# A change to a kernel

A Trainium2 kernel in raw Bass. Each change is traced through the code before it is run; then its result is given, and at the end why.

## The inputs

From the reference program:

~~~python
kernel_name = 'mk_adj_preln_d4_adj_512_2d96b9'
~~~

The reference program's inputs, by name, type and shape:

~~~text
x: float32 [3327, 512]
adj: int32 [3327, 3327]
L0_gnn_W_self: float32 [512, 512]
L0_gnn_b_self: float32 [512]
L0_gnn_W_nb: float32 [512, 512]
L0_gnn_b_nb: float32 [512]
L0_gnn_W_comb: float32 [1024, 512]
L0_gnn_b_comb: float32 [512]
L1_gnn_W: float32 [8, 512, 64]
L1_gnn_a: float32 [8, 128]
L2_gnn_W: float32 [4, 128, 128]
L2_gnn_a: float32 [4, 256]
L3_gnn_W: float32 [512, 512]
L3_gnn_a1: float32 [512]
L3_gnn_a2: float32 [512]
~~~

## The kernel

This version passes the check below. Parts that the changes do not touch are left out, as marked.

~~~python
import concourse.bass as bass
from concourse import mybir
from contextlib import ExitStack
N, D, P = 3327, 512, 128
NT = 26
NEG = -9000000000000000.0
HEADS = [1, 8, 4, 1]
FP32 = mybir.dt.float32
I32 = mybir.dt.int32
ALU = mybir.AluOpType
ACT = mybir.ActivationFunctionType
AX = mybir.AxisListType
class Turns:
    def __init__(self, nc, ctx, name):
        self.sems = {(e, n): ctx.enter_context(nc.semaphore(f"{name}_{e}{n}")) for e in ENGINES for n in (1, 16)}
        self.items = []
        self.last = None
    def turn(self, engine, fn, amount=1):
        item = {"engine": engine, "fn": fn, "amount": amount, "wait": None, "to": None}
        if self.last is not None:
            n = self.last["amount"]
            self.last["to"] = item["wait"] = self.sems[engine, n]
        self.items.append(item)
        self.last = item
    def dma(self, fn):
        self.turn("sync", fn, 16)
# ... lines 27 to 36 left out
        after = {"engine": "sync", "fn": None, "amount": 1, "wait": None, "to": None}
# ... lines 38 to 49 left out
                e.wait_ge(item["wait"], 16 if item["wait"] is self.sems[name, 16] else 1)
                e.sem_clear(item["wait"])
# ... lines 52 to 57 left out
ENGINES = ["sync", "tensor", "vector", "scalar", "gpsimd"]
def rsqrt_steps(y, var, hv, t, wide=False):
    guess = float(0x5F3759DF - (1 << 30) - (1 << 22))
    yield lambda e: e.tensor_scalar(hv, var, 1e-5, -0.5, ALU.add, ALU.mult)
    yield lambda e: e.tensor_scalar(y.bitcast(I32), hv.bitcast(I32), -0.5, guess, ALU.mult, ALU.add)
    for _ in range(3):
        if wide:
            yield lambda e: e.tensor_tensor(t, y, y, ALU.mult)
            yield lambda e: e.tensor_tensor(t, t, hv, ALU.mult)
            yield lambda e: e.scalar_tensor_tensor(y, t, 1.5, y, ALU.add, ALU.mult)
        else:
            yield lambda e: e.tensor_scalar(t, hv, y, y, ALU.mult, ALU.mult)
            yield lambda e: e.tensor_scalar(y, t, 1.5, y, ALU.add, ALU.mult)
def chain_dense(T, nc, g, dr):
    f = g["f"]
    ident, ps, ps2, ps3 = g["ident"], g["ps"], g["ps2"], g["ps3"]
    WE = g["WE"]
    hT = f(0, 4 * N).rearrange("p (k n) -> p k n", n=N)
    WH = f(13312, 26 * D).rearrange("p (t o) -> p t o", o=D)
    base = 13312 * 2
    DB, U = f(base, N), f(base + 3328, N)
    ADJ = f(base + 6656, N).bitcast(I32)
    V = f(base + 9984, N)
    PT = f(base + 13312, NT * P).rearrange("p (t i) -> p t i", i=P)
# ... lines 82 to 85 left out
    XT, YT, VT, H, HT, BI = (f(b2 + D * k, D) for k in range(6))
    W = f(b2 + 3328, 4 * D).rearrange("p (k o) -> p k o", k=4)
    W2 = f(b2 + 3328 + 4 * D, 4 * D).rearrange("p (k o) -> p k o", k=4)
    st = g["small"]
    WDB = f(x0, 4 * P).rearrange("p (k i) -> p k i", i=P)
    def at(e, i):
        return bass.ds(nc.s_assert_within(i * P - ((i + 7) >> 5), 0, N - P, skip_runtime_bounds_check_because="i < 26"), P)
    def add_layer(l, to):
        T.dma(lambda e, i: e.dma_start(XT, (dr["x"] if l <= 1 else dr["XS"][l - 2])[at(e, i), :]))
        if l == 0:
            return
        T.dma(lambda e, i: e.dma_start(YT, dr["Y"][at(e, i), :]))
        if l == 1:
            T.dma(lambda e, i: e.dma_start(VT, dr["V"][at(e, i), :]))
            T.turn("vector", lambda e, i: e.tensor_tensor(YT, YT, VT, ALU.add))
            T.turn("vector", lambda e, i: e.tensor_scalar(YT, YT, 0.0, None, ALU.max))
        if l == 3:
            T.turn("vector", lambda e, i: e.tensor_scalar(VT, YT, 0.0, None, ALU.min))
            T.turn("scalar", lambda e, i: e.activation(VT, VT, ACT.Exp))
            T.turn("vector", lambda e, i: e.tensor_scalar(YT, YT, 0.0, -1.0, ALU.max, ALU.add))
            T.turn("vector", lambda e, i: e.tensor_tensor(YT, YT, VT, ALU.add))
        T.turn("vector", lambda e, i: e.tensor_tensor(XT, XT, YT, ALU.add))
        T.dma(lambda e, i: e.dma_start(to[at(e, i), :], XT))
    for l in range(4):
        NH, F = HEADS[l], D // HEADS[l]
# ... lines 111 to 116 left out
        def nodes(l=l, NH=NH):
# ... lines 118 to 124 left out
            def tr(e, i):
                for k in range(4):
                    last = e.transpose(ps[:, k * P:(k + 1) * P], H[:, k * P:(k + 1) * P], ident)
                return last
            T.turn("tensor", tr)
            T.turn("vector", lambda e, i: e.tensor_copy(HT, ps))
            for k in range(4):
                T.dma(lambda e, i, k=k: e.dma_start(dr["HT"][k, :, at(e, i)], HT[:, k * P:(k + 1) * P]))
            def product(w, n, to):
                def mm(e, i):
                    for k in range(4):
                        last = e.matmul(ps[:, 0:n], HT[:, k * P:(k + 1) * P], w(k), start=k == 0, stop=k == 3)
                    return last
                T.turn("tensor", mm)
            product(lambda k: W[:, k, :], D, None)
            T.turn("vector", lambda e, i: e.tensor_copy(YT, ps))
            T.dma(lambda e, i: e.dma_start(dr["WH"][at(e, i), :], YT))
            if l == 0:
                product(lambda k: W2[:, k, :], D, None)
                T.turn("vector", lambda e, i: e.tensor_tensor(YT, ps, BI, ALU.add))
                T.dma(lambda e, i: e.dma_start(dr["V"][at(e, i), :], YT))
            else:
# ... lines 147 to 154 left out
        for h in range(NH):
            if l:
                T.turn("vector", lambda e, i, l=l, h=h: e.tensor_copy(
                    WDB, WE[:, l - 1, :, h:h + 1].broadcast_to([P, 4, P])))
                for j in range(0, N, D):
                    n = min(D, N - j)
                    def db(e, i, j=j, n=n):
                        for k in range(4):
                            last = e.matmul(ps[:, 0:n], WDB[:, k, :], hT[:, k, j:j + n], start=k == 0, stop=k == 3)
                        return last
                    T.turn("tensor", db)
                    T.turn("vector", lambda e, i, j=j, n=n: e.tensor_copy(DB[:, j:j + n], ps[:, 0:n]))
            def rows(l=l, h=h, F=F):
                T.dma(lambda e, i: e.dma_start(ADJ, dr["adj"][at(e, i), :]))
                if l == 0:
                    T.turn("vector", lambda e, i: e.tensor_scalar(U, ADJ, 0.0, None, ALU.is_gt))
                    T.turn("vector", lambda e, i: e.tensor_reduce(st[:, 10:11], U, AX.X, ALU.add))
                    T.turn("vector", lambda e, i: e.tensor_scalar(st[:, 10:11], st[:, 10:11], 1.0, None, ALU.max))
                else:
                    T.dma(lambda e, i: e.dma_start(st[:, 15:16], dr["S"][at(e, i), h:h + 1], allow_slow_non_contiguous=True))
                    T.turn("vector", lambda e, i: e.tensor_scalar(U, DB, st[:, 15:16], None, ALU.add))
                    T.turn("vector", lambda e, i: e.scalar_tensor_tensor(U, U, 0.2, U, ALU.mult, ALU.max))
                    if l < 3:
                        T.turn("vector", lambda e, i: e.scalar_tensor_tensor(U, ADJ, 0.0, U, ALU.is_gt, ALU.mult))
                        T.turn("vector", lambda e, i: e.tensor_scalar(V, ADJ, 0.0, NEG, ALU.is_le, ALU.mult))
                    else:
                        T.turn("vector", lambda e, i: e.scalar_tensor_tensor(U, ADJ, 0.0, U, ALU.not_equal, ALU.mult))
                        T.turn("vector", lambda e, i: e.tensor_scalar(V, ADJ, 0.0, NEG, ALU.is_equal, ALU.mult))
                    T.turn("vector", lambda e, i: e.tensor_tensor(U, U, V, ALU.add))
                    T.turn("vector", lambda e, i: e.tensor_reduce(st[:, 11:12], U, AX.X, ALU.max))
                    T.turn("vector", lambda e, i: e.tensor_scalar(st[:, 11:12], st[:, 11:12], -1.0, None, ALU.mult))
                    T.turn("scalar", lambda e, i: e.activation(U, U, ACT.Exp, bias=st[:, 11:12], accum_out=st[:, 10:11]))
                T.turn("vector", lambda e, i: e.reciprocal(st[:, 12:13], st[:, 10:11]))
                for c in range(0, NT, 4):
                    js = [(j, min(P, N - j * P)) for j in range(c, min(c + 4, NT))]
                    def tr(e, i, js=js, c=c):
                        for j, n in js:
                            last = e.transpose(ps[0:n, (j - c) * P:(j - c + 1) * P], U[:, j * P:j * P + n], ident)
                        return last
                    T.turn("tensor", tr)
                    full = [j for j, n in js if n == P]
# ... lines 196 to 200 left out
                def mm(e, i):
                    for j in range(NT):
                        n = min(P, N - j * P)
                        last = e.matmul(ps2[:, 0:F], PT[0:n, j, :], WH[0:n, j, h * F:(h + 1) * F],
                                        start=j == 0, stop=j == NT - 1)
                    return last
                T.turn("tensor", mm)
                T.turn("vector", lambda e, i: e.tensor_scalar(V[:, 0:F], ps2[:, 0:F], st[:, 12:13], None, ALU.mult))
# ... lines 209 to 215 left out
NC = 5
NK = 16
SEG = 416
NSEG = 8
HALF = 256
ROW = 2 * HALF + 8
WIDE = 2 * HALF + 16
FAR = 4096.0
class Queues:
    def __init__(self, nc, ctx):
        self.nc, self.ctx = nc, ctx
        self.sem = {e: ctx.enter_context(nc.semaphore(f"q_{e}")) for e in ENGINES[1:]}
        self.count = dict.fromkeys(self.sem, 0)
        self.slots = {}
        self.marks = {}
        self.items = {e: [] for e in ENGINES}
    def op(self, engine, fn, key=None):
        if key is not None:
            self.count[engine] += 1
            assert key not in self.marks, key
            self.marks[key] = (self.sem[engine], self.count[engine])
        self.items[engine].append((fn, self.sem[engine] if key is not None else None, 1))
    def dma(self, engine, fn, slot, key):
        if slot not in self.slots:
            self.slots[slot] = [self.ctx.enter_context(self.nc.semaphore(f"d_{slot}")), 0]
        s = self.slots[slot]
        s[1] += 16
        self.marks[key] = (s[0], s[1])
        self.items[engine].append((fn, s[0], 16))
    def wait(self, engine, *keys):
        for key in keys:
            self.items[engine].append((None, key, 0))
    def emit(self, e, name):
        met = {}
        for fn, x, n in self.items[name]:
            if fn is None:
                sem, value = self.marks[x]
                if met.get(id(sem), 0) < value:
                    met[id(sem)] = value
                    e.wait_ge(sem, value)
            else:
                last = fn(e)
                if x is not None:
                    last.then_inc(x, n)
class Thread:
    def __init__(self, a=0.0, b=1.0):
        self.a, self.b = a, b
        self.ops = []
    def __call__(self, fn, *after, key=None, dep=True):
        self.ops.append((fn, after, key, dep))
def merged(Q, *threads):
    threads = [t for t in threads if t.ops]
    at = sorted((t.a + (t.b - t.a) * (n + 0.5) / len(t.ops), k, n) for k, t in enumerate(threads) for n in range(len(t.ops)))
    if Q.count["vector"]:
        Q.wait("vector", merged.last)
    last = {}
    for _, k, n in at:
        fn, after, key, dep = threads[k].ops[n]
        if dep and n:
            Q.wait("vector", last[k])
        Q.wait("vector", *after)
        last[k] = ("v", Q.count["vector"])
        Q.op("vector", fn, last[k])
        if key is not None:
            Q.marks[key] = Q.marks[last[k]]
        merged.last = last[k]
def sparse(Q, nc, g, dr):
    f, psum = g["f"], g["psum"]
    ident, WE = g["ident"], g["WE"]
    V, S, T, G, SP = "vector", "scalar", "tensor", "gpsimd", "sync"
    HALFROW = NSEG * SEG // 2
    NG = 4
    at = [0]
    def take(n, shape=None, dt=None):
        v = f(at[0], n)
        at[0] += n
        if dt is not None:
            v = v.bitcast(dt)
        return v if shape is None else v.rearrange(shape[0], **shape[1])
    X = take(NT * D, ("p (t o) -> p t o", dict(o=D)))
    SbW, STbW = take(NT * 160), take(NT * 160)
    Sb, STb = (v.bitcast(U8).rearrange("p (t e) -> p t e", t=NT) for v in (SbW, STbW))
    K1 = take(NT * 20, ("p (t c k) -> p t c k", dict(c=NC, k=NK)), U8)
    WLF = [take(4 * WIDE) for _ in range(2)]
    W0 = [w[:, 0:4 * D].rearrange("p (k o) -> p k o", k=4) for w in WLF]
    WL = [w.rearrange("p (k a o) -> p k a o", k=4, a=2) for w in WLF]
    IDX = take(NT * 6, ("p (t c) -> p t c", dict(c=6)), U32)
    SM = take(2 * NT * 16, ("p (a t h) -> p a t h", dict(a=2, h=16)))
    R = take(NT * 18, ("p (t c) -> p t c", dict(c=18)))
    NEGM = take(NT * NK, ("p (t k) -> p t k", dict(k=NK)))
    DEG, END, FL, RDEG, HS = take(NT), take(NT), take(NT), take(NT), take(4 * NT, ("p (k t) -> p k t", dict(k=4)))
    UPPER = take(P)
# ... lines 308 to 311 left out
    H = take(D)
    HT = [take(D, ("p (k i) -> p k i", dict(k=4))) for _ in range(2)]
    WO = [take(WIDE) for _ in range(2)]
    shared = at[0]
    ADJ = [take(N + 1) for _ in range(2)]
    S1, S2 = (take(4 * D, ("p (k o) -> p k o", dict(k=4))) for _ in range(2))
    PA, PB = (v[:, NT * 160 - 4 * D:].rearrange("p (k o) -> p k o", k=4) for v in (SbW, STbW))
    FREE = (NT * 160 - 4 * D) // 160
    AB = WO[1][:, 0:D]
    IO = take(HALFROW // 2, None, FP16)
    MARK = [take(HALFROW, None, FP16) for _ in range(2)]
    CAND, CAND2 = take(64), take(64)
    VO = take(D)
# ... lines 325 to 329 left out
    RS, NM, HV, TT = take(NT), take(NT), take(NT), take(NT)
    assert at[0] <= g["arena_words"], at[0]
    at[0] = shared
    GB = [take(NC * WIDE, ("p (c o) -> p c o", dict(c=NC))) for _ in range(NG)]
    ST32 = take(640)
    SEL = [g["sel"][:, k, :] for k in range(3)] + [take(640)]
    DK = take(NC * NK * 8)
    EM = take(NK * 8)
    U5 = take(NC * 8, ("p (c h) -> p c h", dict(c=NC)))
    Y = take(D)
    VT = [take(D) for _ in range(2)]
# ... lines 341 to 348 left out
    def rows(t):
        return min(P, N - t * P)
    def parts(t):
        return [(0, P)] if t < NT - 1 else [(0, 112), (112, rows(t))]
    def pool(fn, key, *after):
        if pool.last:
            Q.wait(G, pool.last)
        Q.wait(G, *after)
        Q.op(G, fn, key)
        pool.last = key
    pool.last = None
    def iota(out, pattern, base, mult, key):
        pool(lambda e: e.iota(out, pattern=pattern, base=base, channel_multiplier=mult,
                              allow_small_or_imprecise_dtypes=True), key)
    def pieces(engine, dst, src, t, slot, key):
        keys = []
        for q, (a, b) in enumerate(parts(t)):
            Q.dma(engine, lambda e, a=a, b=b: e.dma_start(dst(a, b), src(a, b)), f"{slot}_{q}", (*key, q))
            keys.append((*key, q))
        return keys
    def done(key, t):
        return [(*key, q) for q in range(len(parts(t)))]
    def load_adj(t):
        if t >= 2:
            Q.wait(SP, ("mark", t - 2))
        if t == NT - 1:
            Q.wait(SP, "adjpad")
        buf = ADJ[t % 2].bitcast(I32)
        pieces(SP, lambda a, b: buf[a:b, 0:N], lambda a, b: dr["adj"][t * P + a:t * P + b, :], t, f"adj{t % 2}", ("adj", t))
    def weights(l, key):
        slot, which = (l + 1) % 2, l + 1
        Q.wait(SP, ("pwout", which), *([("pwout", 0), ("pwout", 1)] if l < 3 else []))
        src = dr["PW"][which].rearrange("p (k a o) -> p k a o", k=4, a=2)
        for a in range(2):
            Q.dma(SP, lambda e, a=a: e.dma_start(WL[slot][:, :, a, 0:HALF], src[:, :, a, :]), f"wl{slot}{a}", (*key, a))
    def natural(x):
        return x.rearrange("(k p) o -> p k o", p=P)
    def prep_load(fn, slot, key, *after, engine=G):
        Q.wait(engine, *after)
        Q.dma(engine, fn, slot, key)
    def prep_loads(which):
        w, b = (("W_nb", "b_nb"), ("W_self", "b_self"))[which]
        half = D * (1 - which)
        engine = G if which else SP
        prep_load(lambda e: e.dma_start(PA, natural(dr[w])), f"pa{which}", ("pal", which), *([("ptr", 0, 3)] if which else []), engine=engine)
        prep_load(lambda e: e.dma_start(PB, natural(dr["W_comb"][half:half + D, :])), f"pb{which}", ("pbl", which),
                  *([("pbias", 0)] if which else []), engine=engine)
        prep_load(lambda e: e.dma_start(g["bcol"], dr[b].rearrange("(k p) -> p k", p=P), allow_slow_non_contiguous=True),
                  f"pbc{which}", ("pbc", which), *([("pbias", 0)] if which else []), engine=engine)
# ... lines 398 to 424 left out
    def late_loads():
        Q.dma(SP, lambda e: e.dma_start(X[:, 13:25, :], dr["x"][13 * P:25 * P, :].rearrange("(t p) o -> p t o", p=P)), "xb", "xb")
        Q.wait(SP, "xpad")
        pieces(SP, lambda a, b: X[a:b, NT - 1, :], lambda a, b: dr["x"][(NT - 1) * P + a:(NT - 1) * P + b, :], NT - 1, "xc", ("xc",))
    def first_norm(t0, t1, key, *after):
        v = Thread()
        for t in range(t0, t1):
            v(lambda e, t=t: e.bn_stats(ST6[:, t, :], X[:, t, :]), *(after if t == t0 else []), dep=False)
        for t in range(t0, t1):
            v(lambda e, t=t: e.bn_aggr(MV[:, t, :], ST6[:, t, :]), dep=t == t0)
        for fn in rsqrt_steps(RS[:, t0:t1], MV[:, t0:t1, 1], HV[:, t0:t1], TT[:, t0:t1], True):
            v(fn)
        v(lambda e: e.scalar_tensor_tensor(NM[:, t0:t1], MV[:, t0:t1, 0], -1.0, RS[:, t0:t1], ALU.mult, ALU.mult), key=key)
        return v
    def prep_bank(key, fn, after, out):
        bank = p_prep[len(prep_bank.keys) % 2]
        if len(prep_bank.keys) >= 2:
            Q.wait(T, prep_bank.keys[-2])
        Q.wait(T, *after)
        for c in range(4):
            Q.op(T, lambda e, c=c: fn(e, bank, c), key if c == 3 else None)
        Q.wait(S, key, *out[2])
        Q.op(S, lambda e: e.activation(out[1], bank, ACT.Copy), out[0])
        prep_bank.keys.append(out[0])
    prep_bank.keys = []
    def prep_transposed(name, src, dst, loaded, free):
        for k in range(4):
            prep_bank(("ptr", name, k),
                      lambda e, bank, c, k=k: e.transpose(bank[:, c * P:(c + 1) * P], src[:, c, k * P:(k + 1) * P], ident),
                      [loaded, "ident"], (("pc", name, k), dst[:, k, :], free))
    def prep_product(which, k):
        prep_bank(("pm", which, k),
                  lambda e, bank, c: e.matmul(bank, S1[:, c, k * P:(k + 1) * P], PB[:, c, :], start=c == 0, stop=c == 3),
                  [("pc", which, 3), ("pbl", which)], (("pw", which, k), W0[which][:, k, :], []))
        if k == 3:
            Q.marks["w", 10 * which] = Q.marks["pw", which, 3]
    def prep_bias(which):
        Q.wait(T, ("pbc", which), ("pbl", which))
        for c in range(4):
            Q.op(T, lambda e, c=c: e.matmul(p_bias[0:1, :], g["bcol"][:, c:c + 1], PB[:, c, :], start=which == 0 and c == 0,
                                            stop=False), ("pbias", which) if c == 3 else None)
        if which:
            Q.wait(T, "bcomb", "ones")
            Q.op(T, lambda e: e.matmul(p_bias[0:1, :], g["ones"][0:1, 0:1], g["brow"][0:1, 1, :], start=False, stop=True), "pbsum")
            Q.wait(S, "pbsum")
            Q.op(S, lambda e: e.activation(g["brow"][0:1, 0, :], p_bias[0:1, :], ACT.Copy), "bias")
    def prep_out(which):
        src = W0[which] if which < 2 else S1
        prep_load(lambda e: e.dma_start(dr["PW"][which], src.rearrange("p k o -> p (k o)")), f"pw{which}", ("pwout", which),
                  *([("pw", which, 3)] if which < 2 else []))
    def prep_scores(l, s, *ready):
        NH, F = HEADS[l], D // HEADS[l]
        if l < 3:
            src = dr[f"a{l}"][:, s * F:(s + 1) * F].rearrange("(q h) o -> q h o", q=1)
        else:
            src = dr[f"a3{s}"].rearrange("(q h o) -> q h o", q=1, h=1)
        prep_load(lambda e: e.dma_start(AB.rearrange("p (h o) -> p h o", h=NH), src.broadcast_to([P, NH, F])), "ab", ("ab", l, s))
        pool(lambda e: e.tensor_tensor(S2, S1, AB.unsqueeze(1).broadcast_to([P, 4, D]), ALU.mult), ("pmul", l, s),
             ("ab", l, s), *ready)
    def prep_reduce(l, s):
        v = Thread()
        NH, F = HEADS[l], D // HEADS[l]
        v(lambda e: e.tensor_reduce(WE[:, l - 1, :, 8 - 8 * s:8 - 8 * s + NH], S2.rearrange("p k (h o) -> p k h o", o=F), AX.X, ALU.add),
          ("pmul", l, s), "we0", key=("pred", l, s))
        return v
    def prep_later():
        prep_out(0)
# ... lines 492 to 494 left out
        for h in range(8):
            prep_load(lambda e, h=h: e.dma_start(S1[:, :, h * 64:(h + 1) * 64], natural(dr["W1"][h])), f"s1_{h}", ("s1", h),
                      ("pm", 1, 3))
        prep_scores(1, 0, *[("s1", h) for h in range(8)], ("pm", 1, 3))
        prep_out(2)
        Q.wait(G, ("pmul", 1, 0))
        prep_scores(1, 1, ("pred", 1, 0))
        raw = S2[:, 0, :].rearrange("p (h o) -> p h o", h=4)
        prep_load(lambda e: e.dma_start(raw, dr["W2"].rearrange("h p o -> p h o")), "w2", "w2", ("pred", 1, 1))
        parts4 = [[(0, 1), (1, -1), (2, -1), (3, -1)], [(1, 1), (0, 1), (3, -1), (2, 1)],
                  [(2, 1), (3, 1), (0, 1), (1, -1)], [(3, 1), (2, -1), (1, 1), (0, 1)]]
        for q in range(4):
            for b in range(4):
                c, sign = parts4[q][b]
                dst = S1[:, b, :].rearrange("p (h q o) -> p h q o", h=4, q=4)[:, :, q, :]
                pool(lambda e, dst=dst, c=c, sign=sign: e.tensor_scalar(dst, raw[:, :, c * 32:(c + 1) * 32], float(sign), None, ALU.mult),
                     ("ham", q, b), "w2", ("pwout", 2))
        Q.wait(G, ("ham", 3, 3))
        prep_out(3)
        prep_scores(2, 0)
        Q.wait(G, ("pmul", 2, 0))
        prep_scores(2, 1, ("pred", 2, 0))
        prep_load(lambda e: e.dma_start(S2, natural(dr["W3"])), "w3", "w3", ("pred", 2, 1))
        prep_scores(3, 0, ("pc", 3, 3))
        prep_out(4)
        Q.wait(G, ("pmul", 3, 0))
        prep_scores(3, 1, ("pred", 3, 0))
    def node_h(t, m, scale, bias, *after):
        n = rows(t)
        Q.wait(S, *after)
        if m:
            Q.wait(S, ("tr", m - 1))
        Q.op(S, lambda e: e.activation(H[0:n, :], X[0:n, t, :], ACT.Relu, bias=bias[0:n, :], scale=scale[0:n, :]), ("h", m))
    def node_tr(t, m):
        n = rows(t)
        Q.wait(T, ("h", m))
        if m:
            Q.wait(T, ("ht", m - 1))
        for k in range(4):
            Q.op(T, lambda e, k=k: e.transpose(p_t[:, k * P:k * P + n], H[0:n, k * P:(k + 1) * P], ident[0:n, 0:n]),
                 ("tr", m) if k == 3 else None)
# ... lines 536 to 546 left out
            Q.op(S, lambda e: e.activation(ht[:, :, 0:n], p_t.rearrange("p (k i) -> p k i", k=4)[:, :, 0:n], ACT.Copy),
                 ("ht", m))
    def mark(t):
        Q.wait(S, *done(("adj", t), t), ("mark0", t % 2))
        if t >= 2:
            Q.wait(S, ("scan", t - 2))
        Q.op(S, lambda e: e.activation(MARK[t % 2][:, 0:N], ADJ[t % 2].bitcast(I32)[:, 0:N], ACT.Sign), ("mark", t))
    def scan(t):
        v = Thread()
        mk = MARK[t % 2]
        v(lambda e: e.tensor_tensor(mk.rearrange("p (a n) -> p a n", a=2), mk.rearrange("p (a n) -> p a n", a=2),
                                    IO.unsqueeze(1).broadcast_to([P, 2, HALFROW]), ALU.mult), ("mark", t), "io")
        for s in range(NSEG):
            v(lambda e, s=s: e.max(CAND[:, s * 8:s * 8 + 8], mk[:, s * SEG:(s + 1) * SEG]), dep=s == 0,
              key=("scan", t) if s == NSEG - 1 else None)
        r = R[:, t, :]
        v(lambda e: e.tensor_scalar(CAND2[:, 32:64], CAND[:, 32:64], 0.0, float(HALFROW), ALU.is_gt, ALU.mult))
        v(lambda e: e.tensor_reduce(FL[:, t:t + 1], CAND.rearrange("p (s k) -> p s k", k=8)[:, :, 7], AX.X, ALU.max), dep=False)
        v(lambda e: e.tensor_tensor(CAND[:, 32:64], CAND[:, 32:64], CAND2[:, 32:64], ALU.add))
        v(lambda e: e.max(r[:, 0:8], CAND))
        v(lambda e: e.match_replace(CAND2, r[:, 0:8], CAND, 0.0))
        v(lambda e: e.max(r[:, 8:16], CAND2))
        v(lambda e: e.tensor_scalar(tmp16, r[:, 0:16], 0.0, 0.0, ALU.is_gt, ALU.add, accum_out=DEG[:, t:t + 1]))
        v(lambda e: e.tensor_scalar(tmp16[:, 0:1], DEG[:, t:t + 1], 0.0, float(N + 1), ALU.is_equal, ALU.mult))
        v(lambda e: e.tensor_scalar(DEG[:, t:t + 1], DEG[:, t:t + 1], 1.0, None, ALU.max), key=("deg", t))
        v(lambda e: e.tensor_tensor(r[:, 0:1], r[:, 0:1], tmp16[:, 0:1], ALU.add), dep=False)
        v(lambda e: e.tensor_copy(r[:, 17:18], ROWID), "rowid", dep=False)
        v(lambda e: e.tensor_scalar(NEGM[:, t, :], K16, DEG[:, t:t + 1], -1e30, ALU.is_ge, ALU.mult), "k16",
          key=("r", t))
        return v
    def off(t):
        Q.wait(T, ("deg", t), "upper")
        if t:
            Q.wait(T, ("end", t - 1))
        Q.op(T, lambda e: e.matmul(p_small[:, 0:1], UPPER, DEG[:, t:t + 1], start=True, stop=True), ("off", t))
    def lists(t):
        v = Thread()
        r = R[:, t, :]
        v(lambda e: e.tensor_copy(r[:, 16:17], p_small[:, 0:1]), ("off", t), ("r", t))
        v(lambda e: e.tensor_tensor(END[:, t:t + 1], DEG[:, t:t + 1], p_small[:, 0:1], ALU.add), key=("end", t), dep=False)
        v(lambda e: e.tensor_scalar(A640, E640, r[:, 16:17], None, ALU.is_ge), "e640")
        v(lambda e: e.scalar_tensor_tensor(STF, E640, END[:, t:t + 1], A640, ALU.is_lt, ALU.mult),
          *([("stb", t - 1), ("edges", t - 1)] if t else []), key=("stf", t))
        pe = p_list.rearrange("p (c k) -> p c k", k=18)
        v(lambda e: e.tensor_tensor(kk, EC, pe[:, :, 16], ALU.subtract), ("edges", t), "ec")
        v(lambda e: e.tensor_tensor(K1[:, t, :, :], K16.unsqueeze(1).broadcast_to([P, NC, NK]),
                                    kk.unsqueeze(2).broadcast_to([P, NC, NK]), ALU.is_equal))
        v(lambda e: e.tensor_tensor(Sb[:, t, :].rearrange("p (c i) -> p c i", c=NC), I128.unsqueeze(1).broadcast_to([P, NC, P]),
                                    pe[:, :, 17:18].broadcast_to([P, NC, P]), ALU.is_equal), "i128",
          *([("pm", 1, 3), ("pbias", 1)] if t >= FREE else []), dep=False)
        v(lambda e: e.tensor_tensor(tmp80, K1[:, t, :, :], pe[:, :, 0:NK], ALU.mult), key=("sb", t))
        v(lambda e: e.tensor_reduce(colf, tmp80, AX.X, ALU.add))
        v(lambda e: e.tensor_scalar(z5, colf, 0.0, FAR, ALU.is_equal, ALU.mult))
        v(lambda e: e.scalar_tensor_tensor(IDX[:, t, 0:NC], colf, -1.0, z5, ALU.add, ALU.add), key=("idx", t))
        return v
    def edges(t):
        Q.wait(T, ("stf", t))
        if t:
            Q.wait(T, ("sb", t - 1))
        for c in range(NC):
            Q.op(T, lambda e, c=c: e.matmul(p_list[:, c * 18:(c + 1) * 18], STF[:, c * P:(c + 1) * P], R[:, t, :], start=True, stop=True),
                 ("edges", t) if c == NC - 1 else None)
    def stb(t):
        Q.wait(S, ("stf", t), *([("pm", 1, 3), ("pbias", 1)] if t >= FREE else []))
        Q.op(S, lambda e: e.activation(STb[:, t, :], STF, ACT.Copy), ("stb", t))
    def own(t, which, part):
        n = rows(t)
        key = ("pa", "pb")[which]
        dst = p_own[which]
        if part == 0:
            Q.wait(T, ("ht", t), ("w", 10 * which), "bias", "ones")
            if t:
                Q.wait(T, (("wo", "vo")[which], t - 1))
        for k in (2 * part, 2 * part + 1):
            last = k == 3 and which == 0
            Q.op(T, lambda e, k=k, last=last: e.matmul(dst[0:n, :], HT[t % 2][:, k, 0:n], W0[which][:, k, :], start=k == 0,
                                                       stop=last), (key, t) if last else None)
        if which and part:
            Q.op(T, lambda e: e.matmul(dst[0:n, :], g["ones"][0:1, 0:n], g["brow"][0:1, 0, :], start=False, stop=True), (key, t))
            Q.marks["proj", t] = Q.marks[key, t]
    def own_out(t, which):
        n = rows(t)
        buf = VO if which else WO[0]
        dst = p_own[which]
        name = ("tout", "vout")[which]
        Q.wait(S, (("pa", "pb")[which], t))
        if t:
            Q.wait(S, *done((name, 0, t - 1), t - 1))
        Q.op(S, lambda e: e.activation(buf[0:n, 0:D], dst[0:n, :], ACT.Copy), (("wo", "vo")[which], t))
        Q.wait(SP, (("wo", "vo")[which], t))
        to = dr["V"] if which else dr["T"][0]
        pieces(SP, lambda a, b: to[t * P + a:t * P + b, :], lambda a, b: buf[a:b, 0:D], t, name, (name, 0, t))
    def first_h(t):
        node_h(t, t, RS[:, t:t + 1], NM[:, t:t + 1], "ln0a" if t < 13 else "ln0b")
    def unit(t, which, part):
        if t == 0 and which == part == 0:
            first_h(0)
            node_tr(0, 0)
            node_ht(0, 0, False)
        own(t, which, part)
        if part:
            own_out(t, which)
        if t + 1 < NT:
            if (which, part) == (0, 0):
                first_h(t + 1)
            if (which, part) == (0, 1):
                node_tr(t + 1, t + 1)
            if (which, part) == (1, 0):
                node_ht(t + 1, t + 1, False)
    work = [(1.7, lambda: prep_transposed(0, PA, S1, ("pal", 0), []))]
    work += [(3.5, lambda k=k: prep_product(0, k)) for k in range(4)]
    work += [(3.5, lambda: prep_bias(0)), (1.7, lambda: prep_transposed(1, PA, S1, ("pal", 1), [("pm", 0, 3)]))]
    work += [(3.5, lambda k=k: prep_product(1, k)) for k in range(4)]
    work += [(4.4, lambda: prep_bias(1))]
    work += [(2.2, lambda u=(t, which, part): unit(*u)) for t in range(NT) for which in range(2) for part in range(2)]
    total = sum(w for w, _ in work)
    prep_loads(1)
    prep_later()
    reduces = {7: (1, 0), 9: (1, 1), 12: (2, 0), 14: (2, 1), 18: (3, 0), 20: (3, 1)}
    mark(0)
    spent = 0.0
    for t in range(NT + 1):
        mine = []
        while work and spent + work[0][0] <= total * (t + 1) / NT + 0.01:
            spent += work[0][0]
            mine.append(work.pop(0)[1])
        if t + 1 == NT - 2:
            pool(lambda e: e.memset(ADJ[(NT - 1) % 2][96:P, :], 0.0), "adjpad", ("mark", NT - 3))
        if t == 16:
            prep_transposed(3, S2, S1, "w3", [("pwout", 3), ("pmul", 2, 1)])
        for fn in mine[:len(mine) // 2]:
            fn()
        if t:
            edges(t - 1)
            stb(t - 1)
        if t + 1 < NT:
            mark(t + 1)
        for fn in mine[len(mine) // 2:]:
            fn()
        if t < NT:
            off(t)
        merged(Q, *([scan(t)] if t < NT else []), *([lists(t - 1)] if t else []),
               *([first_norm(0, 13, "ln0a", "xa")] if t == 2 else []),
               *([first_norm(13, NT, "ln0b", "xb", "xpad", *done(("xc",), NT - 1))] if t == 6 else []),
               *([prep_reduce(*reduces[t])] if t in reduces else []))
        if t + 2 < NT:
            load_adj(t + 2)
        if t == 0:
            late_loads()
    end = Thread()
    end(lambda e: e.tensor_reduce(fl[:, 0:1], FL, AX.X, ALU.max), ("idx", NT - 1))
    end(lambda e: e.tensor_reduce(fl[:, 1:2], R[:, :, 15], AX.X, ALU.max), dep=False)
    end(lambda e: e.tensor_reduce(fl[:, 2:3], END, AX.X, ALU.max), dep=False)
    end(lambda e: e.reciprocal(RDEG, DEG), dep=False)
    end(lambda e: e.tensor_scalar(fl[:, 2:3], fl[:, 2:3], float(NC * P), None, ALU.is_gt))
    end(lambda e: e.tensor_reduce(fl[:, 3:4], fl[:, 0:3], AX.X, ALU.max), key="fl")
    Q.wait(T, "fl", ("end", NT - 1))
    Q.op(T, lambda e: e.matmul(p_small[:, 0:1], g["ones"], fl[:, 3:4], start=True, stop=True), "flag0")
    end(lambda e: e.tensor_scalar(g["flag"], p_small[:, 0:1], 0.5, None, ALU.is_gt), "flag0", key="flag")
    merged(Q, end)
    for s in range(NG):
        pool(lambda e, s=s: e.memset(GB[s].rearrange("p c o -> p (c o)"), 0.0), ("g0", s), "flag", ("stb", NT - 1),
             ("vo", NT - 1), *done(("vout", 0, NT - 1), NT - 1))
    pool(lambda e: e.memset(VT[(NT - 1) % 2][96:P, :], 0.0), "vpad")
    def layer(l):
        NH, F = HEADS[l], D // HEADS[l]
        width = ROW if l else D
        par = l % 2
        if l < 3:
            Q.wait(SP, ("mean", l - 1) if l >= 1 else ("proj", NT - 1), ("proj", NT - 1))
            weights(l + 1, ("w", l + 1))
            Q.wait(S, ("mean", l - 1) if l >= 1 else ("proj", NT - 1), ("proj", NT - 1))
            for a in range(2):
                Q.op(S, lambda e, a=a: e.activation(WL[l % 2][:, :, a, HALF:HALF + 8], WE[:, l, :, 8 * a:8 * a + 8], ACT.Copy),
                     ("we", l + 1) if a else None)
        def gather(t):
            i, s = l * NT + t, t % NG
# ... lines 724 to 735 left out
        def sel(t):
            i = l * NT + t
            if i >= 4:
                Q.wait(S, ("num", i - 4))
            if i == 3:
                Q.wait(S, ("g0", 0))
            Q.op(S, lambda e: e.activation(SEL[i % 4], Sb[:, t, :], ACT.Copy), ("sel", i))
        def st32(t):
            i = l * NT + t
            if i == NT:
                Q.wait(S, ("g0", 0))
            if i > NT:
                Q.wait(S, ("sme", i - 1))
            Q.op(S, lambda e: e.activation(ST32, STb[:, t, :], ACT.Copy), ("st32", i))
        def scores(t):
            v = Thread(0.15, 0.2)
            i, s = l * NT + t, t % NG
            d = GB[s][:, :, HALF:HALF + NH]
            dk = DK[:, 0:NC * NK * NH].rearrange("p (c k h) -> p c k h", c=NC, k=NK)
            v(lambda e: e.tensor_tensor(dk, K1[:, t, :, :].unsqueeze(3).broadcast_to([P, NC, NK, NH]),
                                        d.unsqueeze(2).broadcast_to([P, NC, NK, NH]), ALU.mult),
              *[("g", i, c) for c in range(NC)], *([("ell", i - 1)] if i > NT else []), key=("dk", i))
            return v
        def highest(t):
            v = Thread(0.55, 0.95)
            i = l * NT + t
            em = EM[:, 0:NK * NH].rearrange("p (k h) -> p k h", k=NK)
            v(lambda e: e.tensor_tensor(em, p_ell[:, 0:NK * NH].rearrange("p (k h) -> p k h", k=NK),
                                        NEGM[:, t, :].unsqueeze(2).broadcast_to([P, NK, NH]), ALU.add), ("ell", i), key=("em", i))
            v(lambda e: e.tensor_reduce(u8[:, 0:NH], EM[:, 0:NK * NH].rearrange("p (k h) -> p h k", k=NK), AX.X, ALU.max))
            sm = SM[:, par, t, :]
            v(lambda e: e.tensor_tensor(u8[:, 0:NH], u8[:, 0:NH], sm[:, 0:NH], ALU.add), ("sm", l, t), "sm0")
            v(lambda e: e.scalar_tensor_tensor(sm[:, 8:8 + NH], u8[:, 0:NH], 0.2, u8[:, 0:NH], ALU.mult, ALU.max), key=("m8", i))
            return v
        def less_highest(t):
            v = Thread(0.25, 0.5)
            i, s = l * NT + t, t % NG
            d = GB[s][:, :, HALF:HALF + NH]
            pq = p_q[:, 0:NC * 16].rearrange("p (c h) -> p c h", h=16)
            v(lambda e: e.tensor_tensor(U5[:, :, 0:NH], d, pq[:, :, 0:NH], ALU.add), ("sme", i),
              *([("exp", i - 1)] if i > NT else []))
            v(lambda e: e.scalar_tensor_tensor(U5[:, :, 0:NH], U5[:, :, 0:NH], 0.2, U5[:, :, 0:NH], ALU.mult, ALU.max))
            v(lambda e: e.tensor_tensor(U5[:, :, 0:NH], U5[:, :, 0:NH], pq[:, :, 8:8 + NH], ALU.subtract))
            v(lambda e: e.tensor_scalar(U5[:, :, 0:NH], U5[:, :, 0:NH], 0.0, None, ALU.min), key=("u5", i))
            return v
        def ell(t, c):
            i = l * NT + t
            if c == 0:
                Q.wait(T, ("dk", i), ("sel", i), *([("em", i - 1)] if i > NT else []))
            Q.op(T, lambda e: e.matmul(p_ell[:, 0:NK * NH], SEL[i % 4][:, c * P:(c + 1) * P],
                                       DK[:, c * NK * NH:(c + 1) * NK * NH],
                                       start=c == 0, stop=c == NC - 1), ("ell", i) if c == NC - 1 else None)
        def to_edges(t, c):
            i = l * NT + t
            if c == 0:
                Q.wait(T, ("m8", i), ("st32", i), *([("u5", i - 1)] if i > NT else []))
            Q.op(T, lambda e: e.matmul(p_q[:, c * 16:(c + 1) * 16], ST32[:, c * P:(c + 1) * P], SM[:, par, t, :],
                                       start=True, stop=True), ("sme", i) if c == NC - 1 else None)
        def exp(t):
            i = l * NT + t
            Q.wait(S, ("u5", i))
            Q.op(S, lambda e: e.activation(GB[t % NG][:, :, HALF:HALF + NH], U5[:, :, 0:NH], ACT.Exp), ("exp", i))
        def weigh(t, c0, c1):
            v = Thread(0.35, 0.75) if c0 else Thread(0.0, 0.15)
            i, s = l * NT + t, t % NG
            for c in range(c0, c1):
                j = i * NC + c
                row = GB[s][:, c, :]
                p = row[:, HALF:HALF + NH]
                both = row.rearrange("p (a o) -> p a o", a=2)[:, :, 0:HALF]
                if NH == 1:
                    fn = lambda e, both=both, p=p: e.tensor_scalar(both, both, p, None, ALU.mult)
                else:
                    def fn(e, both=both, p=p):
                        both = both.rearrange("p a (h o) -> p a h o", o=F)
                        weight = p.rearrange("p (a h) -> p a h", a=2).unsqueeze(3).broadcast_to([P, 2, NH // 2, F])
                        return e.tensor_tensor(both, both, weight, ALU.mult)
                v(fn, ("exp", i), key=("pgc", j), dep=False)
            return v
        def sums(t, c):
            i, s = l * NT + t, t % NG
            j = i * NC + c
            num = p_num[i % 2]
            if c == 0:
                Q.wait(T, ("sel", i), *([("y", i - 2)] if i >= 2 else []))
            Q.wait(T, ("pgc", j) if l else ("g", i, c))
            first, last = c == 0, c == NC - 1
            both = [(num[:, 0, :], GB[s][:, c, 0:D])]
            if l:
                both = [(num[:, 0, 0:HALF + 8], GB[s][:, c, 0:HALF + 8]), (num[:, 1, 0:HALF], GB[s][:, c, HALF + 8:ROW])]
            for k, (to, rhs) in enumerate(both):
                Q.op(T, lambda e, to=to, rhs=rhs: e.matmul(to, SEL[i % 4][:, c * P:(c + 1) * P], rhs, start=first, stop=last),
                     ("num", i) if last and k == len(both) - 1 else None)
            if last:
                Q.marks["pg", i] = Q.marks["num", i]
        def finish(t):
            v = Thread(0.22, 1.0 if l < 3 else 0.6) if l else Thread()
            i = l * NT + t
            num = p_num[i % 2][:, :, 0:HALF]
            x = X[:, t, :]
            two = lambda b: b.rearrange("p (a o) -> p a o", a=2)
            if l == 0:
                v(lambda e: e.scalar_tensor_tensor(Y, p_num[i % 2][:, 0, :], RDEG[:, t:t + 1], VT[t % 2], ALU.mult, ALU.add),
                  ("num", i), *done(("vin", t), t), key=("y", i))
                v(lambda e: e.scalar_tensor_tensor(x, Y, 0.0, x, ALU.max, ALU.add))
            else:
                v(lambda e: e.tensor_scalar(rden[:, 0:NH], p_num[i % 2][:, 0, HALF:HALF + NH], 1e-30, None, ALU.max), ("num", i))
                v(lambda e: e.reciprocal(rden[:, 0:NH], rden[:, 0:NH]))
                if l == 3:
                    out = VT[t % 2]
                    v(lambda e: e.scalar_tensor_tensor(two(out), num, rden[:, 0:1], two(x), ALU.mult, ALU.add),
                      *(done(("out", t - 2), t - 2) if t >= 2 else []), key=("y", i))
                    return v
                v(lambda e: e.tensor_tensor(Y.rearrange("p (a h o) -> p a h o", a=2, o=F), num.rearrange("p a (h o) -> p a h o", o=F),
                                            rden[:, 0:NH].rearrange("p (a h) -> p a h", a=2).unsqueeze(3).broadcast_to([P, 2, NH // 2, F]),
                                            ALU.mult), key=("y", i))
                if l == 2:
                    v(lambda e: e.tensor_scalar(Y2, Y, 0.0, None, ALU.min), key=("mn", i))
                    v(lambda e: e.scalar_tensor_tensor(Y, Y, 0.0, x, ALU.max, ALU.add))
                    v(lambda e: e.scalar_tensor_tensor(x, Y2, -1.0, Y, ALU.add, ALU.add), ("elu", i))
                else:
                    v(lambda e: e.tensor_tensor(x, x, Y, ALU.add))
            m = i + NT
            st = small[m % 2]
# ... lines 860 to 863 left out
            v(lambda e: e.scalar_tensor_tensor(st[:, 9:10], st[:, 6:7], -1.0, st[:, 8:9], ALU.mult, ALU.mult), key=("ln", m))
            return v
        def finish_out(t):
            i = l * NT + t
            if l == 3:
                out = VT[t % 2]
                Q.wait(SP, ("y", i))
                pieces(SP, lambda a, b: dr["out"][t * P + a:t * P + b, :], lambda a, b: out[a:b, :], t, f"out{t % 2}", ("out", t))
                return
            m = i + NT
            node_h(t, m, small[m % 2][:, 8:9], small[m % 2][:, 9:10], ("ln", m))
        def products(t, k):
            n = rows(t)
            m = (l + 1) * NT + t
            w, ht = WL[l % 2], HT[m % 2]
            if k == 0:
                Q.wait(T, ("ht", m), ("w", l + 1, 0), ("w", l + 1, 1), ("we", l + 1), ("wo", m - 1))
            for a in range(2):
                Q.op(T, lambda e, a=a: e.matmul(p_wh[0:n, a, :], ht[:, k, 0:n], w[:, k, a, :], start=k == 0, stop=k == 3),
                     ("proj", m) if k == 3 and a == 1 else None)
        def products_out(t):
            n = rows(t)
            m = (l + 1) * NT + t
            buf = WO[t % 2]
            Q.wait(S, ("proj", m))
            if t >= 2:
                Q.wait(S, *done(("tout", l + 1, t - 2), t - 2))
            else:
                Q.wait(S, *[k for u in (NT - 2, NT - 1) for k in done(("tout", l, u), u)])
            Q.op(S, lambda e: e.activation(buf.rearrange("p (a o) -> p a o", a=2)[0:n, :, :], p_wh[0:n, :, :], ACT.Copy), ("wo1", m))
            Q.op(S, lambda e: e.activation(SM[0:n, (l + 1) % 2, t, 0:8], p_wh[0:n, 1, HALF:HALF + 8], ACT.Copy), ("wo", m))
            Q.marks["sm", l + 1, t] = Q.marks["wo", m]
            Q.wait(SP, ("wo1", m))
            pieces(SP, lambda a, b: dr["T"][l + 1][t * P + a:t * P + b, :], lambda a, b: buf[a:b, 0:ROW], t, f"to{t % 2}", ("tout", l + 1, t))
        def load_v(t):
            if t >= 2:
                Q.wait(SP, ("y", t - 2))
            else:
                Q.wait(SP, "vpad", *[k for u in range(NT) for k in done(("vout", 0, u), u)])
            pieces(SP, lambda a, b: VT[t % 2][a:b, :], lambda a, b: dr["V"][t * P + a:t * P + b, :], t, f"v{t % 2}", ("vin", t))
        more = l < 3
        la, lb, ls, le, lp = (0, 1, 2, 3, 4) if l else (0, 0, 0, 1, 2)
        for t in range(NT):
            gather(t)
        sel(0)
        if l == 0:
            load_v(0)
        for r in range(NT + lp + 1):
            on = lambda d: 0 <= r - d < NT
            att = lambda d: l > 0 and on(d)
            if on(ls):
                sums(r - ls, 0)
            if more and on(lp):
                node_tr(r - lp, (l + 1) * NT + r - lp)
            for c in range(NC if att(la) else 0):
                ell(r - la, c)
            for c in range(NC if att(lb) else 0):
                to_edges(r - lb, c)
            for c in range(1, NC):
                if on(ls):
                    sums(r - ls, c)
                if more and on(lp):
                    products(r - lp, c - 1)
            merged(Q, *([finish(r - le)] if on(le) else []), *([weigh(r - ls, 0, 3), weigh(r - ls, 3, NC)] if att(ls) else []),
                   *([scores(r - la), highest(r - la)] if att(la) else []),
                   *([less_highest(r - lb)] if att(lb) else []))
            if more and on(lp):
                node_ht(r - lp, (l + 1) * NT + r - lp, True)
            if l == 2 and on(le):
                i = l * NT + r - le
                Q.wait(S, ("mn", i))
                Q.op(S, lambda e: e.activation(Y2, Y2, ACT.Exp), ("elu", i))
            if att(la):
                st32(r - la)
            if att(lb):
                exp(r - lb)
            if r + 1 < NT:
                sel(r + 1)
            if on(le):
                finish_out(r - le)
            if more and on(lp):
                products_out(r - lp)
            if l == 0 and r + 1 < NT:
                load_v(r + 1)
        if more:
            m = (l + 1) * NT + NT - 1
            v = Thread()
            v(lambda e: e.tensor_reduce(hsum, HS, AX.X, ALU.add), ("ht", m))
            v(lambda e: e.tensor_scalar(hsum, hsum, 1.0 / N, None, ALU.mult), key=("hsum", l))
            merged(Q, v)
            Q.wait(T, ("hsum", l))
            for a in range(2):
                for k in range(4):
# ... lines 957 to 965 left out
    for l in range(4):
        layer(l)
    Q.wait(SP, *[k for t in (NT - 2, NT - 1) for k in done(("out", t), t)], *[("pwout", k) for k in range(5)], "pbout")
_W = {"W_self": "L0_gnn_W_self", "b_self": "L0_gnn_b_self", "W_nb": "L0_gnn_W_nb", "b_nb": "L0_gnn_b_nb",
      "W_comb": "L0_gnn_W_comb", "b_comb": "L0_gnn_b_comb", "W1": "L1_gnn_W", "a1": "L1_gnn_a",
      "W2": "L2_gnn_W", "a2": "L2_gnn_a", "W3": "L3_gnn_W", "a30": "L3_gnn_a1", "a31": "L3_gnn_a2"}
def program(nc, ins, out):
    dr = {k: ins[v] for k, v in _W.items()}
    dr.update(x=ins["x"], adj=ins["adj"], out=out)
    with ExitStack() as ctx:
        def scratch(name, shape):
            return nc.dram_tensor(name, shape, FP32, kind="Internal").ap()
# ... lines 978 to 987 left out
        arena = ctx.enter_context(nc.sbuf_tensor("arena", [P, words], FP32))
        misc = ctx.enter_context(nc.sbuf_tensor("misc", [P, 1536], FP32))
        sel = ctx.enter_context(nc.sbuf_tensor("sel", [P, 3, 640], FP32))
        flag = ctx.enter_context(nc.sbuf_tensor("flag", [P, 1], I32))
        psum = ctx.enter_context(nc.psum_tensor("psum", [P, 8, D], FP32))
        def f(o, n):
            return arena[:, o:o + n]
        g = {"f": f, "arena_words": words, "ident": misc[:, 0:128], "ones": misc[:, 128:256],
             "WE": misc[:, 256:448].rearrange("p (l k h) -> p l k h", l=3, k=4),
# ... lines 997 to 1000 left out
        def run(name, emit):
            with nc.Block(name) as block:
                for engine, on in zip(ENGINES, (block.sync, block.tensor, block.vector, block.scalar, block.gpsimd)):
                    on(lambda e, engine=engine: emit(e, engine))
        Q = Queues(nc, ctx)
        sparse(Q, nc, g, dr)
        run("edges", Q.emit)
        Dn = Turns(nc, ctx, "dense")
        chain_dense(Dn, nc, g, dr)
        def fallback(e, name):
            full = e.value_load(g["flag"][0:1, 0:1], min_val=0, max_val=1)
            with e.If(full == 1):
                Dn.emit(e, name)
        run("dense", fallback)
_INS = ["x", "adj", *_W.values()]
def kernel(**inputs):
# ... lines 1017 to 1022 left out
    for name in _INS:
        a = _np.ascontiguousarray(inputs[name])
        arrays[f"in_{name}"] = a
        args[name] = nc.dram_tensor(f"in_{name}", a.shape, _mybir.dt.from_np(a.dtype), kind="ExternalInput").ap()
    out = nc.dram_tensor("out_0", (N, D), _mybir.dt.float32, kind="ExternalOutput").ap()
    program(nc, args, out)
    r = _run(nc, [arrays], core_ids=[0])
    return r.results[0]["out_0"]
~~~

## The check

Each version is built for the chip and then run in the instruction-level simulator with its race detector on. The run must end, and the outputs must be finite and agree with the reference within bounds. A version can fail by a data race, a semaphore race, a deadlock, NaN or inf, wrong values, a read of memory that it has not written, or a refusal by the build. The simulator fills memory that was never written with NaN and refuses most reads of bytes that still belong to an earlier tile.

## Change 1, to the kernel above

~~~diff
--- before.py
+++ after.py
@@ -579,14 +579,17 @@
         if t:
             Q.wait(T, ("end", t - 1))
         Q.op(T, lambda e: e.matmul(p_small[:, 0:1], UPPER, DEG[:, t:t + 1], start=True, stop=True), ("off", t))
-    def lists(t):
-        v = Thread()
+    def spread(t):
+        v = Thread(0.3, 0.8)
         r = R[:, t, :]
         v(lambda e: e.tensor_copy(r[:, 16:17], p_small[:, 0:1]), ("off", t), ("r", t))
         v(lambda e: e.tensor_tensor(END[:, t:t + 1], DEG[:, t:t + 1], p_small[:, 0:1], ALU.add), key=("end", t), dep=False)
         v(lambda e: e.tensor_scalar(A640, E640, r[:, 16:17], None, ALU.is_ge), "e640")
         v(lambda e: e.scalar_tensor_tensor(STF, E640, END[:, t:t + 1], A640, ALU.is_lt, ALU.mult),
           *([("stb", t - 1), ("edges", t - 1)] if t else []), key=("stf", t))
+        return v
+    def lists(t):
+        v = Thread(0.25, 1.0)
         pe = p_list.rearrange("p (c k) -> p c k", k=18)
         v(lambda e: e.tensor_tensor(kk, EC, pe[:, :, 16], ALU.subtract), ("edges", t), "ec")
         v(lambda e: e.tensor_tensor(K1[:, t, :, :], K16.unsqueeze(1).broadcast_to([P, NC, NK]),
@@ -665,27 +668,28 @@
     reduces = {7: (1, 0), 9: (1, 1), 12: (2, 0), 14: (2, 1), 18: (3, 0), 20: (3, 1)}
     mark(0)
     spent = 0.0
-    for t in range(NT + 1):
+    for t in range(NT + 2):
         mine = []
         while work and spent + work[0][0] <= total * (t + 1) / NT + 0.01:
             spent += work[0][0]
             mine.append(work.pop(0)[1])
         if t + 1 == NT - 2:
             pool(lambda e: e.memset(ADJ[(NT - 1) % 2][96:P, :], 0.0), "adjpad", ("mark", NT - 3))
-        if t == 16:
-            prep_transposed(3, S2, S1, "w3", [("pwout", 3), ("pmul", 2, 1)])
+        if 0 <= t - 1 < NT:
+            off(t - 1)
+        if 0 <= t - 2 < NT:
+            edges(t - 2)
+            stb(t - 2)
         for fn in mine[:len(mine) // 2]:
             fn()
-        if t:
-            edges(t - 1)
-            stb(t - 1)
         if t + 1 < NT:
             mark(t + 1)
         for fn in mine[len(mine) // 2:]:
             fn()
-        if t < NT:
-            off(t)
-        merged(Q, *([scan(t)] if t < NT else []), *([lists(t - 1)] if t else []),
+        if t == 16:
+            prep_transposed(3, S2, S1, "w3", [("pwout", 3), ("pmul", 2, 1)])
+        merged(Q, *([scan(t)] if t < NT else []), *([spread(t - 1)] if 0 <= t - 1 < NT else []),
+               *([lists(t - 2)] if 0 <= t - 2 < NT else []),
                *([first_norm(0, 13, "ln0a", "xa")] if t == 2 else []),
                *([first_norm(13, NT, "ln0b", "xb", "xpad", *done(("xc",), NT - 1))] if t == 6 else []),
                *([prep_reduce(*reduces[t])] if t in reduces else []))
@@ -768,11 +772,11 @@
             v(lambda e: e.scalar_tensor_tensor(sm[:, 8:8 + NH], u8[:, 0:NH], 0.2, u8[:, 0:NH], ALU.mult, ALU.max), key=("m8", i))
             return v
         def less_highest(t):
-            v = Thread(0.25, 0.5)
+            v = Thread(0.35, 0.6)
             i, s = l * NT + t, t % NG
             d = GB[s][:, :, HALF:HALF + NH]
             pq = p_q[:, 0:NC * 16].rearrange("p (c h) -> p c h", h=16)
-            v(lambda e: e.tensor_tensor(U5[:, :, 0:NH], d, pq[:, :, 0:NH], ALU.add), ("sme", i),
+            v(lambda e: e.tensor_tensor(U5[:, :, 0:NH], d, pq[:, :, 0:NH], ALU.add), ("sme", i), *([("ell", i + 1)] if t + 1 < NT else []),
               *([("exp", i - 1)] if i > NT else []))
             v(lambda e: e.scalar_tensor_tensor(U5[:, :, 0:NH], U5[:, :, 0:NH], 0.2, U5[:, :, 0:NH], ALU.mult, ALU.max))
             v(lambda e: e.tensor_tensor(U5[:, :, 0:NH], U5[:, :, 0:NH], pq[:, :, 8:8 + NH], ALU.subtract))
@@ -913,12 +917,12 @@
             att = lambda d: l > 0 and on(d)
             if on(ls):
                 sums(r - ls, 0)
+            for c in range(NC if att(lb) else 0):
+                to_edges(r - lb, c)
             if more and on(lp):
                 node_tr(r - lp, (l + 1) * NT + r - lp)
             for c in range(NC if att(la) else 0):
                 ell(r - la, c)
-            for c in range(NC if att(lb) else 0):
-                to_edges(r - lb, c)
             for c in range(1, NC):
                 if on(ls):
                     sums(r - ls, c)
~~~

### Trace

1. The hunks in order.
 - `lists` is split. `spread(t)` (Thread 0.3 to 0.8) has four vector ops: `r[:, 16:17]`, `END`, `A640`, `STF`. `lists(t)` (0.25 to 1.0) keeps seven ops on `p_list`, `K1`, `Sb`, `IDX`.
 - The loop runs to `NT + 2`. `off(t-1)` and then `edges(t-2)`, `stb(t-2)` come at the top, and `merged` takes `scan(t)`, `spread(t-1)`, `lists(t-2)`. `prep_transposed(3, ...)` moves below both halves of `mine`.
 - `less_highest` moves to 0.35 to 0.6 and gains a wait on `("ell", i + 1)`.
 - In `layer`, `to_edges(r - lb)` now precedes `node_tr` and `ell(r - la)` on the tensor queue.

2. Loop trips and keys.
 - t=0: `scan(0)` only.
 - t=1: `off(0)`, then `scan(1)` and `spread(0)`.
 - t=2: `off(1)`, `edges(0)`, `stb(0)`, then `scan(2)`, `spread(1)`, `lists(0)`.
 - t=14: `off(13)`, `edges(12)`, `spread(13)`, `lists(12)`.
 - t=26: `off(25)`, `edges(24)`, `spread(25)`, `lists(24)`.
 - t=27: `edges(25)`, `stb(25)`, `lists(25)`.
 
 Each key is made exactly once for 0..25. `work` is exhausted at t=25, and `mark` and `load_adj` keep their guards.

3. Can the new first-phase order form a cycle? `off(t-1)` needs `deg(t-1)` and `end(t-2)`, both from the vector stream of trip t-1. `edges(t-2)` needs `stf(t-2)` and `sb(t-3)`, also from trip t-1. Vector trip t then waits on `off(t-1)`, `edges(t-2)`, `stb(t-2)`, all queued before it. `mark(t+1)` needs `scan(t-1)`, which is older. Every edge points to earlier work.

4. `STF` is a single buffer. `spread(t-1)` overwrites it under waits `("stb", t-2)` and `("edges", t-2)`, which are its two readers. `stf(0)` has no predecessor. The matmul in `edges(t)` reads all 18 columns of `R[:, t, :]`. Columns 0 to 15 and 17 are covered by `("r", t)` on the first op of `spread`, and column 16 by the chain into `stf`. `END` has `dep=False`, but the next op waits on END's count, so both the copy and `END` are complete before `A640` and `STF` are computed.

5. `p_list` and temporaries. The first op of `lists` lost its dependence on `stf` in its own thread but waits `("edges", t)`, which itself needed `stf(t)`. `edges(t-2)` overwrites `p_list` after `sb(t-3)`, the last PSUM read in `lists(t-3)`. Reuse of `kk`, `tmp80`, `colf`, `z5` between trips is covered by `Q.wait("vector", merged.last)`. The definitions of these temporaries, `A640` and the PSUM names are in lines left out, so no aliasing is assumed.

6. Do `p_small` and `p_list` collide if they share a bank? The Trainium skill's PSUM page says two engines on the same bank and quadrant collide even at different columns.
 - Vector reading `p_small` while `edges(t-2)` writes: the first op of `lists` sits at 0.25+0.75*0.5/7 = 0.304 and waits for `edges(t-2)`. The first of `spread` sits at 0.3+0.5*0.5/4 = 0.363. So the vector queue has already met `edges(t-2)` before it reads `p_small`.
 - Tensor writing `p_small` in `off(t)` while vector reads `p_list`: `off(t)` waits `deg(t)`, op 17 of 21 in `scan`, at 0.83. The last `p_list` read is op 3 of 7, at 0.625. `deg` comes later in the same counted stream.
 
 At t=1 there is no `edges`. At t=27 there is no `spread`. A shared bank would be safe both ways.

7. The arena overlays `PA`, `PB` on the tails of `SbW` and `STbW`, with FREE = (4160-2048)//160 = 13. `Sb[:, 13]` and `STb[:, 13]` are now written in trip 15, still under `("pm", 1, 3)` and `("pbias", 1)`. Preparation weighs 39.3 of 268.1, at 10.3 a trip, so those matmuls are queued by trip 3 and the waits can be met.

8. Does moving `prep_transposed(3, ...)` stall its consumers? Its load `w3` needs `pred(2, 1)` from vector trip 14. Its result feeds `pmul(3, 0)` and `pred(3, 0)` in trip 18. Trip 16 of the vector needs only `off(15)` and `edges(14)`, queued ahead of it. The bank alternation uses `prep_bank.keys[-2]` as before. There is no loop.

9. End of the phase. `end` waits `idx(25)`, and the merge before it is waited whole. `flag0` writes `p_small` after `fl` and `end(25)`. The `GB` memsets wait for `flag`, `stb(25)` and the V stores, so `STF`, `CAND` and `ADJ` are no longer in use.

10. Layers 1 to 3, tensor order in round r: `sums(r-2,0)`, `to_edges(r-1)`, `node_tr(r-4)`, `ell(r)`. Formerly `sme(r-1)` implied that `ell(r)` had ended. Now `ell(r)` may be writing when `sme(r-1)` is reached. If `p_ell` and `p_q` share a bank, does `less_highest(r-1)` read against it? Its first op now waits `("ell", i + 1)`, which is `ell(r)`, so the guarantee is restored. Its later ops chain on it.

11. Opposite direction on that bank: `to_edges(r-1)` waits `m8(r-1)`, later than `em(r-1)`, and `u5(r-2)`. `ell(r)` follows on the same queue, and also waits `em(r-1)`. The five `ell` matmuls stay contiguous, so no other `start=True` falls inside their accumulation; each `to_edges` matmul is its own closed group. Clearing bits leaves data intact, as the PSUM page says, so `p_q` survives `ell(r)`.

12. Can the new wait hang? `ell(r)` needs `dk(r)`, at 0.175 in the vector round, ahead of `less_highest` at 0.381. Ahead of it on tensor, `sums(r-2,0)` needs the first `pgc`, at 0.025, and `y(r-4)` from round r-1. `node_tr(r-4)` needs `h` and `ht` from round r-1. `sel(r)` is queued on scalar in round r-1. In round 26, t=25 has `t + 1 < NT` false, so no missing key is named. In round 1, `ell(1)` exists.

13. In layer 2, `finish` waits for `elu`. The scalar queue reaches that Exp after `node_ht(r-4)`, which needs `tr`. `to_edges(r-1)` now stands before `tr`, but needs `m8(r-1)`, `st32(r-1)` and `u5(r-2)`, all from the previous round. `exp(r-1)` comes after the elu op and is not needed by it. No cycle arises.

14. Weighing: the riskiest new access is the vector read of `p_q` beside `ell(r)`, closed by `*([("ell", i + 1)] if t + 1 < NT else [])`. The second is `p_small` beside `edges(t-2)`, closed by the thread offsets 0.304 and 0.363. Arithmetic is unchanged. The forecast is a pass, with residual doubt on the unseen buffer definitions.

Verdict before the run: it passes the check (chance of passing: 90 in 100).

### Result

The version passed the check.

## Why change 1 passed

A near version failed with a data race:

~~~text
PsumBankConflict: PSUM bank conflict (core 0): DVE READ(psum) and the earlier PE WRITE(psum) both use PSUM bank 0, partitions 0-31, and nothing orders them: the earlier instruction is PE instruction #1049 and engine DVE is only synchronized with PE instructions through #1044.
Prior Instruction I-1913 :  PE Matmult out=[dt.float32@psum_set+128:[[4096, 128], [1, 128]]] in=[dt.float32@arena_set+44246:[[49700, 128], [1, 128]], dt.float32@arena_set+43606:[[49700, 128], [1, 128]]] start_tensor_calc=False stop_tensor_calc=True tile_size=(128, 128) tile_position=(0, 0)  update:S[q_tensor]++1
[cut]
~~~

From that version to this one:

~~~diff
--- before.py
+++ after.py
@@ -777,5 +777,5 @@
             d = GB[s][:, :, HALF:HALF + NH]
             pq = p_q[:, 0:NC * 16].rearrange("p (c h) -> p c h", h=16)
-            v(lambda e: e.tensor_tensor(U5[:, :, 0:NH], d, pq[:, :, 0:NH], ALU.add), ("sme", i),
+            v(lambda e: e.tensor_tensor(U5[:, :, 0:NH], d, pq[:, :, 0:NH], ALU.add), ("sme", i), *([("ell", i + 1)] if t + 1 < NT else []),
               *([("exp", i - 1)] if i > NT else []))
             v(lambda e: e.scalar_tensor_tensor(U5[:, :, 0:NH], U5[:, :, 0:NH], 0.2, U5[:, :, 0:NH], ALU.mult, ALU.max))
~~~

The change could most easily have broken at `less_highest`. The tensor queue now issues `to_edges(r - lb, c)` before `ell(r - la, c)`, so `("sme", i)` no longer covers `ell` of the next tile. In the old order it did: matmuls complete in program order, and `ell` stood in front.

The near version lacks only `*([("ell", i + 1)] if t + 1 < NT else [])`. Its message shows DVE reading bank 0 while PE instruction #1049, writing 128 columns at psum word 128, is unordered. 128 is `NK * NH` with eight heads, so this is likely the last layer-1 `ell` matmul, against the `less_highest` read of `p_q`. DVE was synchronized through #1044, and the gap of five equals `NC`.

The deciding rule is in the Trainium skill's PSUM page and in the message: two engines on one bank and quadrant need an order, even at different columns.

With the added key, `ell(r)` ends before the reads. The following `ell(r+1)` waits on `em(r)`, at 0.60 in the vector round, after the last `p_q` read at about 0.51. No cycle arises, since `ell(r)` needs `dk(r)` at 0.175, ahead of the first `less_highest` op at 0.381. In the last round `t + 1 < NT` is false and no `ell` follows within the layer.

On a chip. No chip run of this version is shown, and a pass in the simulator leaves that open.

The trace in hindsight. The forecast was right. Steps 10 to 12 decided it: they name the lost implication, the added key that restores it, and the absence of a cycle. Step 8 is loose in its word "only": vector trip 16 also waits for `stb(14)` and `mark(16)`, both queued ahead of `prep_transposed(3, ...)`, so its conclusion stands. The recount agrees: 0.304 and 0.363 in step 6, 39.3 of 268.1 in step 7, 0.175 and 0.381 in step 12; step 6 counts its ops from zero. Steps 6, 10 and 11 met PSUM placements in left-out lines and treated a shared bank as a condition; step 5 noted the left-out definitions and assumed no aliasing. Step 13 leaned on `node_ht`, partly left out. The message now settles that bank 0 holds the blamed matmul output and a DVE read nobody ordered, and the pass settles for the simulator that the new waits end.

To carry over. When matmul groups are reordered on the tensor queue, look for each reader whose semaphore used to imply that another group in the same PSUM bank had finished, and check that it is still ordered after that group, by a wait of its own or one already met on its queue, without closing a cycle.
